# A change to a kernel

A Trainium2 kernel in Tile for eight cores. Each change is traced through the code before it is run; then its result is given, and at the end why.

## The inputs

From the reference program:

~~~python
kernel_name = 'mk_hybrid_d1_jaxref_r8_1ef91c'
~~~

The reference program's inputs, by name, type and shape, before any split over the cores:

~~~text
L0_attn_a_x: bfloat16 [4, 1024, 128]
L0_attn_a_Wq: bfloat16 [128, 128]
L0_attn_a_Wk: bfloat16 [128, 128]
L0_attn_a_Wv: bfloat16 [128, 128]
L0_attn_a_lambda_params: bfloat16 [4]
L0_attn_a_g1: bfloat16 [128]
L0_attn_a_g2: bfloat16 [8]
L0_attn_a_g3: bfloat16 [128]
L0_attn_a_W1: bfloat16 [128, 128]
L0_attn_a_W2: bfloat16 [128, 128]
L0_attn_b_w_qkv: bfloat16 [384, 128]
L0_attn_b_w_out: bfloat16 [128, 128]
L0_attn_b_b_out: bfloat16 [128]
L0_ffn_gate_w: bfloat16 [32, 128]
L0_ffn_gate_up_w: bfloat16 [32, 128, 128]
L0_ffn_down_w: bfloat16 [32, 128, 64]
~~~

## The kernel

This version passes the check below. Parts that the changes do not touch are left out, as marked.

~~~python
import contextlib
import heapq
import numpy as np
import ml_dtypes
from concourse import bass, mybir
F32 = mybir.dt.float32
BF = mybir.dt.bfloat16
HF = mybir.dt.float16
AF = mybir.ActivationFunctionType
OP = mybir.AluOpType
AX = mybir.AxisListType
EPS = float(np.finfo(np.float32).eps)
NEG = -1.0e30
STOP = 0
def input_shard_spec():
    return {"L0_attn_a_x": (("core_a", "core_b"), "hbm", None)}
def _consts():
    p = np.arange(128)
    same = (p[:, None] // 8 == p[None, :] // 8).astype(np.float32)
    mod8 = (p[:, None] % 8 == p[None, :] % 8).astype(np.float32)
    ident = np.eye(128, dtype=np.float32)
    k = np.arange(64)[:, None]
    j = np.arange(128)[None, :]
    ok = np.where(j < 64, j > k, (j - 64) <= k)
    m_in = np.where(ok, 0.0, NEG)
    m_first = np.where(ok & (j >= 64), 0.0, NEG)
    pick = np.zeros((64, 8, 128))
    for u in range(8):
        pick[u, u] = 1.0
    mask = np.concatenate([np.broadcast_to(m_in[:, None], (64, 8, 128)), pick], 0)
    mask0 = np.concatenate([np.broadcast_to(m_first[:, None], (64, 4, 128)), pick[:, 0:4]], 0)
    rm = np.concatenate([np.tile(np.eye(64), (1, 8)), np.zeros((64, 512))], 0)
    hm = np.stack([(p % 32) // 8 == h for h in range(4)], 1).astype(np.float32)
    d = (p % 8)[:, None]
    cols = np.concatenate([np.where(d < 4, 0.125, 0.0), np.where(d >= 4, -0.125, 0.0), hm], 1)
    bf = ml_dtypes.bfloat16
    ca = np.concatenate([ident, same, mod8], 1).astype(bf)
    cm = mask.reshape(128, 1024).astype(bf)
    rm = rm.astype(bf)
    first = np.stack([(mask0 if r % 2 == 0 else mask[:, 0:4]).reshape(128, 512) for r in range(8)], 0).astype(bf)
    mrow = np.stack([m_first if r % 2 == 0 else m_in for r in range(8)] + [m_in], 0).reshape(9, 8192)
    mrow = (mrow == 0.0).astype(bf)
    return ca, cm, first, cols.astype(np.float32), rm, mrow
class Buf:
    def __init__(self, make, tag=None):
        self.make, self.tag, self._t = make, tag, None
        self.reg, self.users, self.left, self.end = {}, 0, 0, 0.0
    @property
    def t(self):
        if self._t is None:
            self._t = self.make()
        return self._t
    def __getitem__(self, i):
        return self.t[i]
class Op:
    __slots__ = ("i", "engs", "fn", "deps", "outs", "bufs", "alloc", "lat", "act", "prio", "left", "ready", "eng", "phase", "xfer")
LAT = {"PE": 200.0, "V": 110.0, "A": 150.0, "G": 110.0, "SP": 0.0}
SELF = {"PE": 0.0, "V": 90.0, "A": 110.0, "G": 60.0, "SP": 0.0}
ACT_SETS = {"exp": ("natural_log_exp_and_others", "exp_and_others"), "ln": ("natural_log_exp_and_others",),
            "gelu": ("gelu_and_others",), "silu": ("silu_and_others",),
            "tanh": ("silu_and_others", "gelu_and_others", "exp_and_others")}
TABLE = 1280.0
class Sched:
    def __init__(self, slots):
        self.ops, self.slots = [], slots
    def add(self, engs, fn, r=(), w=(), alloc=(), lat=0.0, act=None, bias=0.0, phase=0, xfer=None):
        o = Op()
        o.i, o.engs, o.fn, o.alloc, o.lat, o.act, o.prio = len(self.ops), engs, fn, list(alloc), lat, act, bias
        o.deps, o.outs, o.bufs, o.phase, o.xfer = set(), [], set(), phase, xfer
        for acc, wr in [(a, False) for a in r] + [(a, True) for a in w]:
            b, k = acc if isinstance(acc, tuple) else (acc, None)
            o.bufs.add(b)
            b.reg.setdefault(k, [None, []])
            for kk, (lw, rd) in b.reg.items():
                if k is None or kk is None or kk == k:
                    if lw is not None and lw is not o:
                        o.deps.add(lw)
                    if wr:
                        o.deps.update(x for x in rd if x is not o)
            if wr:
                for kk in list(b.reg):
                    if k is None or kk == k:
                        b.reg[kk] = [o, []]
            else:
                b.reg[k][1].append(o)
        for b in alloc:
            b.first = o
        for b in o.bufs:
            b.users += 1
            if b.tag and b.first is not o:
                o.deps.add(b.first)
        self.ops.append(o)
        return o
    def order(self):
# ... lines 95 to 99 left out
        for o in reversed(self.ops):
            c = min(o.engs.values()) + o.lat
            o.prio += c + max((x.prio + (LAT[min(o.engs, key=o.engs.get)]) for x in o.outs), default=0.0)
        free = {e: 0.0 for e in LAT}
        nslot = {t: [0.0] * n for t, n in self.slots.items()}
# ... lines 105 to 110 left out
        phases = [o.phase for o in self.ops if o.act] + [99]
        while pend:
            best = None
            for o in pend:
# ... lines 115 to 170 left out
def kernel(tc, ins, outs):
    nc = tc.nc
    pid = nc.partition_id()
    ca, cm, cfirst, ccol, rm, mrow = _consts()
    ca_d = nc.inline_tensor(ca, name="cst_a")
    cm_d = nc.inline_tensor(cm, name="cst_m")
    cf_d = nc.inline_tensor(cfirst, name="cst_first")
    cc_d = nc.inline_tensor(ccol, name="cst_col")
    rm_d = nc.inline_tensor(rm, name="cst_rm")
    mr_d = nc.inline_tensor(mrow, name="cst_mrow")
    W = lambda n: ins["L0_" + n]
    out = outs[0]
    ENG = {"V": nc.vector, "A": nc.scalar, "G": nc.gpsimd, "PE": nc.tensor, "SP": nc.sync}
    sc = Sched({"x": 4, "m": 2, "acc": 2})
    with contextlib.ExitStack() as es:
        sp = es.enter_context(tc.sbuf_pool(name="sbuf", bufs=1))
        ps = es.enter_context(tc.psum_pool(name="psum", bufs=1))
        dr = es.enter_context(tc.tile_pool(name="dram", bufs=1, space=bass.MemoryType.DRAM))
        cnt = [0]
        rot = {}
        def S(shape, dt, name):
            return Buf(lambda: sp.tile(shape, dt, name=name))
        def T(shape, dt, name, bufs=1):
            lst = rot.setdefault(name, [[], 0])
            k = lst[1] % bufs
            lst[1] += 1
            if len(lst[0]) <= k:
                lst[0].append(S(shape, dt, f"{name}_{k}"))
            return lst[0][k]
        def P(tag="x", dt=F32):
            cnt[0] += 1
            nm = f"ps{cnt[0]}"
            return Buf(lambda: ps.tile([128, 512] if dt == F32 else [128, 1024], dt, name=nm, tag=tag, bufs=sc.slots[tag]), tag)
        def mm(out, lhsT, rhs, n, r, w, start=True, stop=True, alloc=(), f32=False, tp=None):
            kw = {"tile_position": tp} if tp else {}
            sc.add({"PE": max(26.0, n / 1.7 * (4 if f32 else 1)) + 3},
                   lambda e: e.matmul(out(), lhsT=lhsT(), rhs=rhs(), start=start, stop=stop, skip_group_check=True, **kw), r, w, alloc)
        def tr(out, in_, idn, r, w, alloc=(), f32=False):
            sc.add({"PE": 60.0 * (2 if f32 else 1)}, lambda e: e.transpose(out(), in_(), idn()), r, w, alloc)
        def act(out, in_, fn, n, r, w, psum=True, bias=None, scale=1.0, tab=None, phase=0):
            c = (50 if psum else 92) + n * 0.833 + (93 if bias else 0)
            def f(e):
                if bias:
                    e.activation(out(), in_(), fn, bias=bias(), scale=scale)
                else:
                    e.activation(out(), in_(), fn, scale=scale)
            sc.add({"A": c}, f, r, w, act=tab, phase=phase)
        def copy(out, in_, n, r, w, on="VA", rate=1.0, psum=True):
            cost = {"V": 69 + n / 0.96 / rate, "A": (50 if psum else 92) + n * 0.833, "G": 80 + n * 0.75}
            def f(e):
                (e.copy if e is nc.scalar else e.tensor_copy)(out(), in_())
            sc.add({k: cost[k] for k in on}, f, r, w)
        def tt(out, a, b, op, n, r, w, rate=1.0, on="V"):
            cost = {"V": 69 + n / 0.96 / rate, "G": 180 + n * 1.82}
            sc.add({k: cost[k] for k in on}, lambda e: e.tensor_tensor(out(), a(), b(), op), r, w)
        def ts(out, a, s1, s2, op0, op1, n, r, w, rate=1.0, ptr=0):
            sc.add({"V": 69 + n / 0.96 / rate + 60 * ptr},
                   lambda e: e.tensor_scalar(out(), a(), s1() if callable(s1) else s1, s2() if callable(s2) else s2, op0, op1)
                   if op1 is not None else
                   e.tensor_scalar(out(), a(), s1() if callable(s1) else s1, None, op0), r, w)
        def vec(fn, n, r, w, on="V", alloc=()):
            sc.add({on: 69 + n / 0.96}, fn, r, w, alloc)
        xb = S([128, 4, 128], BF, "xb")
        xv = W("attn_a_x")[0].rearrange("(t p) f -> p t f", p=128)
        cat = S([128, 384], BF, "cat")
        wnat = S([128, 9, 128], BF, "wnat")
        lam = S([128, 4], BF, "lam")
        prow = S([1, 4, 128], BF, "prow")
        ccol_t = S([128, 6], F32, "ccol")
        gnat = S([32, 128], BF, "gnat")
        cmt = S([128, 8, 128], BF, "cmt")
        mfirst = S([128, 4, 128], BF, "mfirst")
        rmh = [S([128, 512], BF, f"rmh{i}") for i in range(2)]
        gun = S([128, 16, 2, 128], BF, "gun")
        dnat = S([128, 32, 64], BF, "dnat")
        def dma(q, out, in_, r, w, xfer=50.0, bias=0.0):
            sc.add({q: {"SP": 450.0, "A": 740.0, "G": 520.0}[q]}, lambda e: e.dma_start(out=out(), in_=in_()), r, w, lat=1500.0,
                   xfer=xfer, bias=bias)
        dma("SP", lambda: xb[:, 2:4, :], lambda: xv[:, 2:4, :], [], [(xb, 1)], 370.0, 1e6)
        dma("A", lambda: cat[:], lambda: ca_d[:, :], [], [cat], 280.0, 1e6)
        dma("G", lambda: prow[:, 0, :], lambda: W("attn_a_g1")[:].unsqueeze(0), [], [(prow, 0)], 10.0, 1e6)
        for q, i, nm in (("SP", 1, "Wk"), ("A", 2, "Wv"), ("SP", 0, "Wq")):
            dma(q, lambda i=i: wnat[:, i, :], lambda nm=nm: W("attn_a_" + nm)[:, :], [], [(wnat, i)], 190.0, 8e5 - 1e4 * i)
        dma("SP", lambda: xb[:, 0:2, :], lambda: xv[:, 0:2, :], [], [(xb, 0)], 370.0, 9e5)
        dma("G", lambda: ccol_t[:], lambda: cc_d[:, :], [], [ccol_t], 50.0, 7e5)
        dma("G", lambda: lam[:], lambda: W("attn_a_lambda_params")[:].unsqueeze(0).broadcast_to((128, 4)), [], [lam], 50.0, 8e5)
        dma("G", lambda: prow[:, 1, :].rearrange("o (h d) -> o h d", d=8),
            lambda: W("attn_a_g2")[:].unsqueeze(0).unsqueeze(0).broadcast_to((1, 16, 8)), [], [(prow, 1)], 10.0, 6e5)
        dma("G", lambda: prow[:, 2, :], lambda: W("attn_a_g3")[:].unsqueeze(0), [], [(prow, 2)], 10.0, 5e5)
        for i, nm in ((3, "W1"), (4, "W2")):
            dma("SP", lambda i=i: wnat[:, i, :], lambda nm=nm: W("attn_a_" + nm)[:, :], [], [(wnat, i)], 190.0, 8e5 - 1e4 * i)
        dma("SP", lambda: gnat[:], lambda: W("ffn_gate_w")[:, :], [], [gnat], 50.0, 3e5)
        guv = W("ffn_gate_up_w")[:, :, :].rearrange("(j e) (u c) f -> e c j u f", e=2, u=2)
        for e in range(2):
            for u in range(2):
                dma("SP", lambda e=e, u=u: gun[64 * e:64 * e + 64, :, u, :], lambda e=e, u=u: guv[e][:, :, u, :], [],
                    [(gun, (e, u))], xfer=1460.0, bias=-40000.0)
        dma("SP", lambda: dnat[:], lambda: W("ffn_down_w")[:, :, :].rearrange("e f c -> f e c"), [], [dnat], xfer=2900.0, bias=-50000.0)
        dma("SP", lambda: wnat[:, 5:8, :], lambda: W("attn_b_w_qkv")[:, :].rearrange("(c p) f -> p c f", p=128), [],
            [(wnat, 5), (wnat, 6), (wnat, 7)], xfer=550.0, bias=-60000.0)
        dma("SP", lambda: wnat[:, 8, :], lambda: W("attn_b_w_out")[:, :], [], [(wnat, 8)], xfer=180.0, bias=-60000.0)
        dma("SP", lambda: prow[:, 3, :], lambda: W("attn_b_b_out")[:].unsqueeze(0), [], [(prow, 3)], bias=-60000.0)
        dma("SP", lambda: cmt[:].rearrange("p u f -> p (u f)"), lambda: cm_d[:, :], [], [cmt], xfer=700.0, bias=-60000.0)
        dma("G", lambda: mfirst[:].rearrange("p u f -> p (u f)"), lambda: cf_d[bass.ds(pid, 1), :, :].rearrange("o p f -> (o p) f"),
            [], [mfirst], xfer=370.0, bias=-60000.0)
        for i in range(2):
            dma("SP", lambda i=i: rmh[i][:], lambda: rm_d[:, :], [], [rmh[i]], xfer=370.0, bias=-60000.0)
        ident, same, mod8 = (lambda: cat[:, 0:128]), (lambda: cat[:, 128:256]), (lambda: cat[:, 256:384])
        onesr = S([1, 128], BF, "onesr")
        onesr1 = S([128, 1], BF, "onesr1")
        o128 = S([128, 128], BF, "o128")
        epsr = S([128, 1], F32, "epsr")
        mhalf = S([128, 2], F32, "mhalf")
        for b, v, n in ((onesr, 1.0, 128), (onesr1, 1.0, 1), (o128, 1.0 / 128.0, 128), (epsr, EPS, 1), (mhalf, -0.5, 2)):
            vec(lambda e, b=b, v=v: e.memset(b[:], v), n, [], [b])
        identh = S([128, 128], HF, "identh")
        copy(lambda: identh[:], ident, 128, [cat], [identh], "V", 4.0)
        identf = S([128, 128], F32, "identf")
# ... lines 289 to 293 left out
        blk8 = S([128, 128], BF, "blk8")
        ts(lambda: blk8[:], same, 0.125, None, OP.mult, None, 128, [cat], [blk8], 4.0)
        put = S([128, 8, 128], BF, "put")
        sc.add({"G": 880.0}, lambda e: e.memset(put[:], 0.0), [], [put])
        for d in range(8):
            sc.add({"G": 150.0}, lambda e, d=d: e.tensor_copy(put[:, d, :].rearrange("p (h d) -> p h d", d=8)[:, :, d],
                                                             same().rearrange("p (h d) -> p h d", d=8)[:, :, 0]), [cat], [put])
        every = S([128, 9, 64], HF, "every")
        sc.add({"G": 510.0}, lambda e: e.memset(every[:], 0.0), [], [every])
        vx = S([128, 8, 16, 9], BF, "vx")
        sc.add({"G": 1000.0}, lambda e: e.memset(vx[:], 1.0), [], [vx])
        g28 = S([128, 1], F32, "g28")
        pc2 = P("m")
# ... lines 307 to 309 left out
        copy(lambda: gcol[:, 1:3], lambda: pc2[:, 1:3], 2, [pc2], [(gcol, 1)], "V")
        ts(lambda: g28[:], lambda: gcol[:, 1:2], 0.8, None, OP.mult, None, 1, [(gcol, 1)], [g28])
        lp = S([128, 2], F32, "lp")
        vec(lambda e: e.tensor_tensor(lp[:], lam[:, 0::2], lam[:, 1::2], OP.mult), 2, [lam], [lp])
        le = S([128, 2], F32, "le")
        act(lambda: le[:], lambda: lp[:], AF.Exp, 2, [lp], [le], psum=False, tab="exp")
        lmb = S([128, 1], F32, "lmb")
        vec(lambda e: e.scalar_tensor_tensor(lmb[:], le[:, 0:1], 0.2, le[:, 1:2], OP.add, OP.subtract), 1, [le], [lmb])
        mcol = S([128, 1], F32, "mcol")
        vec(lambda e: e.scalar_tensor_tensor(mcol[:], ccol_t[:, 1:2], lmb[:], ccol_t[:, 0:1], OP.mult, OP.add), 60, [lmb, ccol_t], [mcol])
        msum = S([128, 128], BF, "msum")
        ts(lambda: msum[:], mod8, lambda: mcol[:], None, OP.mult, None, 128, [cat, mcol], [msum], 4.0, 1)
        wT = S([128, 8, 128], BF, "wT")
        wvr = S([128, 8, 128], BF, "wvr")
# ... lines 324 to 327 left out
        def wtr(idx, on="VA"):
            pt = P("x", BF)
            n = len(idx)
            for k, i in enumerate(idx):
                tr(lambda k=k: pt[:, k * 128:(k + 1) * 128], lambda i=i: wnat[:, i, :], ident, [(wnat, i), cat], [pt],
                   [pt] if k == 0 else [])
            copy(lambda: wT[:, idx[0]:idx[0] + n, :], lambda: pt[:, 0:n * 128].rearrange("p (i f) -> p i f", i=n), 128 * n,
                 [pt], [(wT, i) for i in idx], on)
        def late_weights():
            wtr([5, 6, 7])
            wov = S([128, 2, 64], BF, "wov")
            copy(lambda: wov[:].rearrange("p b (a d) -> p b a d", d=8),
                 lambda: wnat[:, 8, :].rearrange("p (a b d) -> p b a d", b=2, d=8), 128, [(wnat, 8)], [wov], "G")
            pt = P("x", BF)
            for i in range(2):
                tr(lambda i=i: pt[0:64, i * 128:(i + 1) * 128], lambda i=i: wov[:, i, :], ident, [wov, cat], [pt],
                   [pt] if i == 0 else [])
            copy(lambda: woT[:], lambda: pt[0:64, 0:256].rearrange("p (i f) -> p i f", i=2), 256, [pt], [woT])
        def gate_weights():
            pt = P("m", BF)
            tr(lambda: pt[:, 0:32], lambda: gnat[:], lambda: ident()[0:32, 0:32], [gnat, cat], [pt], [pt])
            copy(lambda: gwT[:], lambda: pt[:, 0:32], 32, [pt], [gwT])
        def moe_weights():
            gunf = lambda: gun[:].rearrange("p j u c -> p (j u) c")
            guTf = lambda: guT[:].rearrange("p j u c -> p (j u c)")
            dTf = lambda: dT[:].rearrange("p j c -> p (j c)")
            dnf = lambda: dnat[:].rearrange("p (j e) c -> p j (e c)", e=2)
            for src, srct, dst, dstt, nk in ((gunf, gun, guTf, guT, 4), (dnf, dnat, dTf, dT, 2)):
                for k in range(nk):
                    q = P("x", BF)
                    for i in range(8):
                        tr(lambda i=i, k=k, q=q, src=src: q[:, i * 128:(i + 1) * 128], lambda i=i, k=k, src=src: src()[:, 8 * k + i, :],
                           ident, [srct, cat], [q], [q] if i == 0 else [])
                    copy(lambda k=k, dst=dst: dst()[:, 1024 * k:1024 * (k + 1)], lambda q=q: q[:], 1024, [q], [(dstt, k)], "VA", 2.0)
# ... lines 362 to 364 left out
        for i, nm in ((1, "A"), (0, "B")):
# ... lines 366 to 368 left out
        hA, hB = halves
        def norm(s, src, srcr, dst, t, mix=False):
            st, mv, rs = T([128, 6], F32, f"st{s.nm}{t}", 2), T([128, 2], F32, f"mv{s.nm}{t}", 2), T([128, 1], F32, f"rs{s.nm}{t}", 2)
            vec(lambda e: e.bn_stats(st[:], src()), 128, [srcr], [st])
            vec(lambda e: e.bn_aggr(mv[:], st[:]), 4, [st], [mv])
            c0, c1_ = (1.0 + EPS, 1e-5 * EPS) if mix else (1.0, 1e-5)
            ts(lambda: rs[:], lambda: mv[:, 1:2], c0, c1_, OP.mult, OP.add, 1, [mv], [rs])
            sc.add({"G": 510.0}, lambda e: e.tensor_tensor(rs[:], rs[:], mhalf[:, 0:1], OP.pow), [rs, mhalf], [rs])
            ts(lambda: dst[:, t, :], src, lambda: mv[:, 0:1], lambda: rs[:], OP.subtract, OP.mult, 128, [srcr, mv, rs], [(dst, t)], 2.0, 2)
        def a_ln(s):
            xn = T([128, 2, 128], HF, "xn" + s.nm, 2)
            pt = P("m", HF)
            for t in range(2):
                norm(s, lambda t=t: xb[:, 2 * s.i + t, :], (xb, s.i), xn, t, mix=True)
            for t in range(2):
                tr(lambda t=t: pt[:, t * 128:(t + 1) * 128], lambda t=t: xn[:, t, :], lambda: identh[:], [(xn, t), identh], [pt],
                   [pt] if t == 0 else [])
            s.xnT = S([128, 256], HF, "xnTa" + s.nm)
            ts(lambda: s.xnT[:], lambda: pt[:, 0:256], lambda: gcol[:, 0:1], None, OP.mult, None, 256, [pt, (gcol, 0)], [s.xnT], 1.0, 1)
# ... lines 388 to 401 left out
        def prod(s, psrc, other, mode, name, dt):
            o = S([128, 512], dt, name)
            if mode:
                cp = S([128, 512], HF, name + "c")
                copy(lambda: cp[:], lambda: psrc[:], 512, [psrc], [cp], "A")
                tt(lambda: v2(o), lambda: v2(cp), other, OP.mult, 512, [cp, s.r], [o], 2.0, "G" if mode == 2 else "V")
            else:
                tt(lambda: v2(o), lambda: v2(psrc), other, OP.mult, 512, [psrc, s.r], [o])
            return o
# ... lines 411 to 427 left out
        def chan_rms(s, src, srcr, red, redr, name, dt, psum):
            sq = S([128, 256], BF, name + "sq" + s.nm)
            act(lambda: sq[:], src, AF.Square, 256, [srcr], [sq], psum=psum)
            pm = P("m")
            mm(lambda: pm[:, 0:256], red, lambda: sq[:], 256, [sq, redr], [pm], alloc=[pm])
            ln = S([128, 256], F32, name + "ln" + s.nm)
            act(lambda: ln[:], lambda: pm[:, 0:256], AF.Ln, 256, [pm, epsr], [ln], bias=lambda: epsr[:], tab="ln")
            rs = S([128, 256], dt, name + "rs" + s.nm)
            act(lambda: rs[:], lambda: ln[:], AF.Exp, 256, [ln], [rs], psum=False, scale=-0.5, tab="exp")
            return rs
# ... lines 438 to 460 left out
        def m_gate(s, li):
# ... lines 462 to 503 left out
            cD = Buf(lambda: dr.tile([32, 256], BF, name=f"cD{li}{nm}"))
# ... lines 505 to 511 left out
        def m_experts(s, li, dst, evac):
            nm, x, xTb, wB = s.nm, s.x, s.xTb, s.wB
            acc = P("acc")
            for jj in range(8):
                pg, pu = P(), P()
                for u, q in ((0, pg), (1, pu)):
                    for k in range(2):
                        mm(lambda k=k, q=q: q[:, 256 * k:256 * k + 256], lambda jj=jj, k=k, u=u: guT[:, 2 * jj + k, u, :], lambda: xTb[:], 256,
                           [(guT, jj // 2), xTb], [q], alloc=[pg, pu] if (k == 0 and u == 0) else [])
                sg = T([128, 512], HF, "sg" + nm, 3)
                act(lambda sg=sg: sg[:], lambda pg=pg: pg[:], AF.Silu, 512, [pg], [sg], tab="silu", phase=2 + 2 * li)
                hh = T([128, 512], BF, "hh" + nm, 8)
                if jj in evac:
                    uc = T([128, 512], HF, "uc" + nm, 2)
                    copy(lambda uc=uc: uc[:], lambda pu=pu: pu[:], 512, [pu], [uc], "A")
                    tt(lambda hh=hh: hh[:], lambda uc=uc: uc[:], lambda sg=sg: sg[:], OP.mult, 512, [uc, sg], [hh], 2.0)
                else:
                    tt(lambda hh=hh: hh[:], lambda pu=pu: pu[:], lambda sg=sg: sg[:], OP.mult, 512, [pu, sg], [hh])
                h2 = T([128, 512], BF, "h2" + nm, 5)
                tt(lambda h2=h2: h2[:], lambda hh=hh: hh[:], lambda jj=jj: wB[:, 2 * jj:2 * jj + 2, :].rearrange("p j n -> p (j n)"),
                   OP.mult, 512, [hh, (wB, (jj // 4, 0)), (wB, (jj // 4, 1))], [h2], 2.0, "G" if jj in (0, 2, 4) else "V")
                for k in range(2):
                    for t in range(2):
# ... lines 535 to 541 left out
            s.x = dst
        xT = S([128, 576], HF, "xTe")
        kT = S([128, 576], HF, "kT")
        qx = S([128, 8, 4, 64], HF, "qx")
        isq8 = float(1.0 / np.sqrt(8.0))
        halo = S([128, 64], HF, "halo")
        def b_ln(s):
            x = s.x
            xn = T([128, 2, 128], HF, "xn" + s.nm, 2)
            pt = P("m", HF)
            for t in range(2):
                norm(s, lambda t=t: x[:, t, :], (x, t), xn, t)
            for t in range(2):
                tr(lambda t=t: pt[:, t * 128:(t + 1) * 128], lambda t=t: xn[:, t, :], lambda: identh[:], [(xn, t), identh], [pt],
                   [pt] if t == 0 else [])
            c0 = 64 + 256 * s.i
            copy(lambda: xT[:, c0:c0 + 256], lambda: pt[:, 0:256], 256, [pt], [(xT, s.nm)])
            if s.i == 1:
                copy(lambda: halo[:], lambda: pt[:, 192:256], 64, [pt], [halo])
                def f(e):
                    with tc.collective(replica_groups=[list(range(8))], shared_outs=[every[:, 1:9, :]], sems=1) as cc:
                        (recv,) = cc.sems
                        cc.remote_dma_broadcast_einops(every[:, 1:9, :], halo[:], remote_sem=recv, repeat="R p f -> S p R f")
                        cc.wait_inc(recv, 16, acquire=[every[:, 1:9, :]])
                sc.add({"G": 1500.0}, f, [halo], [every], lat=500.0)
        def b_halo():
            vec(lambda e: e.tensor_copy(xT[:, 0:64], every[:, bass.ds(pid, 1), :].rearrange("p o f -> p (o f)")), 64, [every], [(xT, "h")])
            pk = P("m")
            mm(lambda: pk[:, 0:64], lambda: wT[:, 6, :], lambda: xT[:, 0:64], 64, [(wT, 6), (xT, "h")], [pk], alloc=[pk])
            copy(lambda: kT[:, 0:64], lambda: pk[:, 0:64], 64, [pk], [(kT, "h")])
        def b_qk(s):
            c0 = 64 + 256 * s.i
            pq = P("m")
            for i in range(2):
                mm(lambda i=i: pq[:, 256 * i:256 * i + 256], lambda i=i: wT[:, 6 - i, :], lambda: xT[:, c0:c0 + 256], 256,
                   [(wT, 6 - i), (xT, s.nm)], [pq], alloc=[pq] if i == 0 else [])
            copy(lambda: kT[:, c0:c0 + 256], lambda: pq[:, 0:256], 256, [pq], [(kT, s.nm)])
            qs = T([128, 256], HF, "qs" + s.nm)
            copy(lambda: qs[:], lambda: pq[:, 256:512], 256, [pq], [qs])
            s.qs = qs
            for hh in range(4):
                ts(lambda hh=hh: qx[:, 4 * s.i:4 * s.i + 4, hh, :], lambda: qs[:].rearrange("p (b q) -> p b q", b=4),
                   lambda hh=hh: ccol_t[:, 2 + hh:3 + hh], None, OP.mult, None, 256, [qs, ccol_t], [(qx, (s.nm, hh))], 4.0, 1)
        flag = S([1, 1], mybir.dt.int32, "flag")
        LIMIT = float((76.0 * np.sqrt(8.0) / 128.0) ** 8)
        freg = []
        def b_guard():
            gm = S([128, 2, 128], BF, "gd_g")
            pq, pm = S([128, 2, 128], BF, "gd_p"), S([128, 2, 128], BF, "gd_2")
            ev = S([128, 256], F32, "gd_e")
            sm = lambda: same().unsqueeze(1).broadcast_to((128, 2, 128))
            p = P("m")
            for k in range(2):
                mm(lambda k=k: p[:, 128 * k:128 * k + 128], lambda k=k: wT[:, 5 + k, :], lambda k=k: wT[:, 5 + k, :], 128, [(wT, 5 + k)], [p],
                   start=(k == 0), stop=(k == 1), alloc=[p] if k == 0 else [])
            tt(lambda: gm[:], lambda: p[:, 0:256].rearrange("p (k f) -> p k f", k=2), sm, OP.mult, 256, [p, cat], [gm])
            p2 = P("m")
            for k in range(2):
# ... lines 600 to 606 left out
            copy(lambda: ev[:], lambda: p3[:, 0:256], 256, [p3], [ev], "A")
            tt(lambda: pm[:, 0, :], lambda: ev[:, 0:128], lambda: ev[:, 128:256], OP.mult, 128, [ev], [pm], on="G")
            p4 = P("m")
            mm(lambda: p4[:, 0:128], same, lambda: pm[:, 0, :], 128, [pm, cat], [p4], alloc=[p4])
            hs = S([128, 1], F32, "gd_s")
            bad = S([128, 1], BF, "gd_b")
            vec(lambda e: e.tensor_reduce(hs[:], p4[:, 0:128], AX.X, OP.add), 128, [p4], [hs])
            ts(lambda: bad[:], lambda: hs[:], LIMIT, None, OP.is_lt, None, 1, [hs], [bad])
            ts(lambda: bad[:], lambda: bad[:], -1.0, 1.0, OP.mult, OP.add, 1, [bad], [bad])
            p5 = P("m")
            mm(lambda: p5[0:1, 0:1], lambda: bad[:], lambda: onesr1[:], 1, [bad, onesr1], [p5], alloc=[p5])
            copy(lambda: flag[:], lambda: p5[0:1, 0:1], 1, [p5], [flag], "V")
            sc.add({"G": 150.0}, lambda e: freg.append(e.value_load(flag[0:1, 0:1])), [flag], [])
        def b_max(s):
            Kp, Qp = T([64, 8, 128], HF, "fb_k"), T([64, 8, 64], HF, "fb_q")
            Mk = T([64, 8, 128], BF, "fb_m")
            mx, nm = T([64, 64], F32, "fb_x"), T([64, 64], BF, "fb_n")
            qs, rh, i = s.qs, rmh[s.i], s.i
            def body(g):
                ws = gun[0:64, :, :, :].rearrange("p j u c -> p (j u c)").bitcast(F32)
                Sc = ws[:, 0:1024].rearrange("p (q k) -> p q k", q=8)
                Tm = ws[:, 1024:2048].rearrange("p (q k) -> p q k", q=8)
                kD, qD = dr.tile([128, 320], HF, name=f"kD{i}"), dr.tile([128, 256], HF, name=f"qD{i}")
                mD = dr.tile([64, 64], BF, name=f"mD{i}")
                g.dma_start(out=kD[:], in_=kT[:, 256 * i:256 * i + 320])
                g.dma_start(out=qD[:], in_=qs[:])
                for b in range(4):
                    pr = slice(16 * b, 16 * b + 16)
                    g.dma_start(out=Kp[pr, :, :], in_=kD[:].rearrange("(h c) n -> h c n", c=8)[:, :, 64 * b:64 * b + 128])
                    g.dma_start(out=Qp[pr, :, :], in_=qD[:].rearrange("(h c) n -> h c n", c=8)[:, :, 64 * b:64 * b + 64])
                for j in range(8):
                    q8, k8, m8 = slice(8 * j, 8 * j + 8), slice(64 + 8 * j, 72 + 8 * j), slice(1024 * j, 1024 * j + 1024)
                    p0 = 16 if i == 0 else 0
                    if p0:
                        g.dma_start(out=Mk[0:16, :, :].rearrange("p q n -> p (q n)"), in_=mr_d[bass.ds(pid, 1), m8].broadcast_to((16, 1024)))
                    g.dma_start(out=Mk[p0:64, :, :].rearrange("p q n -> p (q n)"), in_=mr_d[8:9, m8].broadcast_to((64 - p0, 1024)))
                    for c in range(8):
                        g.tensor_tensor((Tm if c else Sc), Qp[:, c, q8].unsqueeze(2).broadcast_to((64, 8, 128)),
                                        Kp[:, c, :].unsqueeze(1).broadcast_to((64, 8, 128)), OP.mult)
                        if c:
                            g.tensor_tensor(Sc, Sc, Tm, OP.add)
                    for c in range(8):
                        g.tensor_tensor((Tm[:, :, 0] if c else mx[:, q8]), Qp[:, c, q8], Kp[:, c, k8], OP.mult)
                        if c:
                            g.tensor_tensor(mx[:, q8], mx[:, q8], Tm[:, :, 0], OP.add)
                    g.tensor_tensor(Sc, Sc, mx[:, q8].unsqueeze(2).broadcast_to((64, 8, 128)), OP.subtract)
                    g.tensor_tensor(Sc, Sc, Mk[:], OP.mult)
                    w = 64
                    while w:
                        lo, hi, d = Sc[:, :, 0:w], Sc[:, :, w:2 * w], Tm[:, :, 0:w]
                        g.tensor_tensor(d, hi, lo, OP.subtract)
                        g.tensor_scalar(d, d, 0.0, None, OP.max)
                        g.tensor_tensor(lo, lo, d, OP.add)
                        w //= 2
                    g.tensor_tensor(mx[:, q8], mx[:, q8], Sc[:, :, 0], OP.add)
                g.tensor_scalar(nm[:], mx[:], -1.0, None, OP.mult)
                g.dma_start(out=mD[:], in_=nm[:])
                for t in range(2):
                    for k in range(2):
                        r0 = 16 * (2 * t + k)
                        g.dma_start(out=rh[64 + 4 * t:68 + 4 * t, 256 * k:256 * k + 256],
                                    in_=mD[r0:r0 + 16, :].rearrange("(g h) q -> g (h q)", h=4))
            def f(e):
                with tc.If(freg[0] > 0):
                    body(e)
            sc.add({"G": 200.0}, f, [(kT, z) for z in xreg(4 * i) + xreg(4 * i + 2)] + [qs, mfirst], [rh, Kp, Qp, Mk, gun, mx, nm])
        def xreg(b):
            return {0: ["h", "B"], 4: ["B", "A"]}.get(b, ["B"] if b < 4 else ["A"])
        def b_v(s, bs):
            pv = P("m")
            for i, b in enumerate(bs):
                mm(lambda i=i: pv[:, i * 128:(i + 1) * 128], lambda b=b: xT[:, 64 * b:64 * b + 128], lambda: wT[:, 7, :], 128,
                   [(xT, k) for k in xreg(b)] + [(wT, 7)], [pv], alloc=[pv] if i == 0 else [])
            n = len(bs)
            copy(lambda: vx[:, bs[0]:bs[0] + n, :, 0:8], lambda: pv[:, 0:128 * n].rearrange("p (b h d) -> p b h d", b=n, d=8), 128 * n,
                 [pv], [(vx, b) for b in bs])
        def b_sc(s, b):
            prob = S([128, 4, 2, 256], BF, f"prob{b}")
            pss = [P() for _ in range(4)]
            rh = rmh[s.i]
            def f(e):
                for g in range(4):
                    u = 4 * ((b // 2) % 2) + g
                    if b == 0:
                        e.matmul(pss[g][:, 0:256], lhsT=mfirst[:, u, :], rhs=rh[:, 0:256], start=True, stop=False, skip_group_check=True)
                        e.matmul(pss[g][:, 256:512], lhsT=cmt[:, u, :], rhs=rh[:, 256:512], start=False, stop=False, skip_group_check=True)
                    else:
                        e.matmul(pss[g][:], lhsT=cmt[:, u, :], rhs=rh[:], start=True, stop=False, skip_group_check=True)
                for k in range(2):
                    for g in range(4):
                        e.matmul(pss[g][:, 256 * k:256 * k + 256], lhsT=kT[32 * g:32 * g + 32, 64 * (b + k):64 * (b + k) + 128],
                                 rhs=qx[32 * g:32 * g + 32, b + k, :, :].rearrange("p h q -> p (h q)"),
                                 start=False, stop=(k == 1), tile_position=(32 * g, 0), skip_group_check=True)
            sc.add({"PE": 1700.0}, f, [mfirst, cmt, rh] + [(kT, z) for z in xreg(b) + xreg(b + 1)] + [(qx, (s.nm, h)) for h in range(4)],
                   pss, alloc=pss)
            for g in range(4):
                act(lambda g=g: prob[:, g, :, :].rearrange("p k n -> p (k n)"), lambda g=g: pss[g][:], AF.Exp, 512, [pss[g]], [(prob, g)],
                    scale=isq8, tab="exp", phase=3)
            s.prob[b] = prob
        def b_ctx(s, b):
            t = b // 2 - 2 * s.i
            prob, x = s.prob[b], s.x
            pv = P("acc")
            for g in range(4):
                for k in range(2):
                    for hq in range(2):
                        hp = 2 * g + hq
                        c = 144 * k + 18 * hp
                        mm(lambda c=c: pv[:, c:c + 18], lambda k=k, g=g, hq=hq: prob[:, g, k, 128 * hq:128 * hq + 128],
                           lambda k=k, hp=hp: vx[:, b + k, 2 * hp:2 * hp + 2, :].rearrange("p h d -> p (h d)"), 18,
                           [(prob, g), (vx, b + k)], [pv], g + k + hq == 0, g + k + hq == 5, [pv] if g + k + hq == 0 else [])
            pvv = lambda: pv[:, 0:288].rearrange("p (a e d) -> p a e d", e=2, d=9)
            rc = T([128, 16, 1], F32, "rc", 2)
            vec(lambda e: e.reciprocal(rc[:], pvv()[:, :, 0, 8:9]), 100, [pv], [rc])
            cn = T([128, 2, 64], BF, "cn", 2)
            for e in range(2):
                r0 = slice(64 * e, 64 * e + 64)
                tt(lambda r0=r0: cn[r0, :, :].rearrange("p k (a d) -> p (k a) d", d=8), lambda r0=r0, e=e: pvv()[r0, :, e, 0:8],
                   lambda r0=r0: rc[r0, :, :].broadcast_to((64, 16, 8)), OP.mult, 128, [pv, rc], [(cn, e)])
            pt = P("m", BF)
            for k in range(2):
                tr(lambda k=k: pt[0:64, 128 * k:128 * k + 128], lambda k=k: cn[:, k, :], ident, [cn, cat], [pt], [pt] if k == 0 else [])
            ctxT = T([64, 2, 2, 64], BF, "ctxT", 2)
            copy(lambda: ctxT[:], lambda: pt[0:64, 0:256].rearrange("p (k e q) -> p e k q", k=2, e=2), 256, [pt], [ctxT])
            po = P("m")
            for e in range(2):
                mm(lambda: po[:, 0:128], lambda e=e: ctxT[:, e, :, :].rearrange("p k q -> p (k q)"), lambda e=e: woT[:, e, :], 128,
                   [ctxT, woT], [po], e == 0, False, [po] if e == 0 else [])
            mm(lambda: po[:, 0:128], lambda: onesr[:], lambda: prow[0:1, 3, :], 128, [onesr, (prow, 3)], [po], False, True)
            x3 = s.x3
            tt(lambda: x3[:, t, :], lambda: x[:, t, :], lambda: po[:, 0:128], OP.add, 128, [(x, t), po], [(x3, t)])
        allx = S([128, 2, 8, 256], BF, "allx")
        ov = out[:, :, :].rearrange("a (u i t p) f -> p (a u) i t f", u=2, p=128, i=2)
        def send(s):
            y = s.x
            def f(e):
                with tc.collective(replica_groups=[list(range(8))], shared_outs=[allx[:, s.i, :, :]], sems=1) as cc:
                    (recv,) = cc.sems
                    cc.remote_dma_broadcast_einops(allx[:, s.i, :, :], y[:].rearrange("p t f -> p (t f)"), remote_sem=recv,
                                                   repeat="R p f -> S p R f")
                    cc.wait_inc(recv, 16, acquire=[allx[:, s.i, :, :]])
            sc.add({"G": 1000.0}, f, [y], [(allx, s.i)], lat=4000.0)
            for t in range(2):
                dma("SP", lambda t=t: ov[:, :, s.i, t, :], lambda t=t: allx[:, s.i, :, 128 * t:128 * t + 128], [(allx, s.i)], [], 1450.0)
        def emit():
            res = sc.order()
            print("list schedule: %.1f us" % (sc.finish / 1e3))
            with tc.manual_schedule():
                nc.scalar.preload_act_table_set("natural_log_exp_and_others")
                for o, e in res:
                    if o is None:
                        nc.scalar.preload_act_table_set(e)
                    else:
                        o.fn(ENG[e])
        def stop(k):
            if STOP == k:
                for s in halves:
                    y = S([128, 2, 128], BF, "yy" + s.nm)
                    x = s.x
                    vec(lambda e, x=x, y=y: e.tensor_copy(y[:], x[:]), 256, [x], [y])
                    s.x = y
                    send(s)
                emit()
            return STOP == k
        a_ln(hA)
        a_ln(hB)
        wtr([0, 1])
        ptv = P("x", BF)
        tr(lambda: ptv[:, 0:128], lambda: wnat[:, 2, :], ident, [(wnat, 2), cat], [ptv], [ptv])
        for c in range(2):
            copy(lambda c=c: wvr[:, 4 * c:4 * c + 4, :].rearrange("p d (h e) -> p d h e", e=8),
                 lambda c=c: ptv[:, 0:128].rearrange("p (h d) -> p d h", d=8)[:, 4 * c:4 * c + 4, :].unsqueeze(3).broadcast_to((128, 4, 16, 8)),
                 512, [ptv], [(wvr, c)])
        wtr([3, 4])
# ... lines 781 to 791 left out
            m_gate(s, 0)
            m_experts(s, 0, S([128, 2, 128], F32, "x2" + s.nm), (1, 3, 5, 6))
        if stop(2):
            return
        hA.x3 = S([128, 2, 128], F32, "x3A")
        hB.x3 = S([128, 2, 128], F32, "x3B")
        b_ln(hA)
        b_qk(hA)
        b_v(hA, [5, 6, 7])
        b_max(hA)
        b_sc(hA, 6)
        b_ctx(hA, 6)
        b_ln(hB)
        b_qk(hB)
        b_v(hB, [1, 2, 3, 4])
        b_sc(hA, 4)
        b_ctx(hA, 4)
        hA.x = hA.x3
        b_halo()
        b_v(hB, [0])
        b_max(hB)
        b_sc(hB, 2)
        b_ctx(hB, 2)
        b_sc(hB, 0)
        b_ctx(hB, 0)
        hB.x = hB.x3
        if stop(3):
            return
        for s in halves:
            m_gate(s, 1)
            m_experts(s, 1, S([128, 2, 128], BF, "y" + s.nm), (1, 3, 5, 6))
            send(s)
        emit()
~~~

## The check

Each version is built for the chip and then run in the instruction-level simulator with its race detector on. The run must end, and the outputs must be finite and agree with the reference within bounds. A version can fail by a data race, a semaphore race, a deadlock, NaN or inf, wrong values, a read of memory that it has not written, or a refusal by the build. The simulator fills memory that was never written with NaN and refuses most reads of bytes that still belong to an earlier tile. Tile gives a tile its slot at its first write; tiles of one tag take their slots in the order in which the code first writes them, while other ready work may be reordered; a deadlock over slots is found when the kernel is built.

## Change 1, to the kernel above

~~~diff
--- before.py
+++ after.py
@@ -24,22 +24,22 @@
     ok = np.where(j < 64, j > k, (j - 64) <= k)
     m_in = np.where(ok, 0.0, NEG)
     m_first = np.where(ok & (j >= 64), 0.0, NEG)
-    pick = np.zeros((64, 8, 128))
-    for u in range(8):
-        pick[u, u] = 1.0
-    mask = np.concatenate([np.broadcast_to(m_in[:, None], (64, 8, 128)), pick], 0)
-    mask0 = np.concatenate([np.broadcast_to(m_first[:, None], (64, 4, 128)), pick[:, 0:4]], 0)
+    pick = np.zeros((64, 4, 128))
+    for g in range(4):
+        pick[g, g] = 1.0
+    mask = np.concatenate([np.broadcast_to(m_in[:, None], (64, 4, 128)), pick], 0)
+    mask0 = np.concatenate([np.broadcast_to(m_first[:, None], (64, 4, 128)), pick], 0)
     rm = np.concatenate([np.tile(np.eye(64), (1, 8)), np.zeros((64, 512))], 0)
     hm = np.stack([(p % 32) // 8 == h for h in range(4)], 1).astype(np.float32)
     d = (p % 8)[:, None]
     cols = np.concatenate([np.where(d < 4, 0.125, 0.0), np.where(d >= 4, -0.125, 0.0), hm], 1)
     bf = ml_dtypes.bfloat16
     ca = np.concatenate([ident, same, mod8], 1).astype(bf)
-    cm = mask.reshape(128, 1024).astype(bf)
+    cm = mask.reshape(128, 512).astype(bf)
     rm = rm.astype(bf)
-    first = np.stack([(mask0 if r % 2 == 0 else mask[:, 0:4]).reshape(128, 512) for r in range(8)], 0).astype(bf)
-    mrow = np.stack([m_first if r % 2 == 0 else m_in for r in range(8)] + [m_in], 0).reshape(9, 8192)
-    mrow = (mrow == 0.0).astype(bf)
+    first = np.stack([(mask0 if r % 2 == 0 else mask).reshape(128, 512) for r in range(8)], 0).astype(bf)
+    mrow = np.stack([m_first.T if r % 2 == 0 else m_in.T for r in range(8)] + [m_in.T], 0).astype(bf)
+    hm = np.stack([(p % 32) // 8 == h for h in range(4)], 1).astype(np.float32)
     return ca, cm, first, cols.astype(np.float32), rm, mrow
 class Buf:
     def __init__(self, make, tag=None):
@@ -238,9 +238,9 @@
         prow = S([1, 4, 128], BF, "prow")
         ccol_t = S([128, 6], F32, "ccol")
         gnat = S([32, 128], BF, "gnat")
-        cmt = S([128, 8, 128], BF, "cmt")
+        cmt = S([128, 4, 128], BF, "cmt")
         mfirst = S([128, 4, 128], BF, "mfirst")
-        rmh = [S([128, 512], BF, f"rmh{i}") for i in range(2)]
+        rmh = [S([128, 512], BF, f"rmh{i}") for i in range(4)]
         gun = S([128, 16, 2, 128], BF, "gun")
         dnat = S([128, 32, 64], BF, "dnat")
         def dma(q, out, in_, r, w, xfer=50.0, bias=0.0):
@@ -270,10 +270,10 @@
             [(wnat, 5), (wnat, 6), (wnat, 7)], xfer=550.0, bias=-60000.0)
         dma("SP", lambda: wnat[:, 8, :], lambda: W("attn_b_w_out")[:, :], [], [(wnat, 8)], xfer=180.0, bias=-60000.0)
         dma("SP", lambda: prow[:, 3, :], lambda: W("attn_b_b_out")[:].unsqueeze(0), [], [(prow, 3)], bias=-60000.0)
-        dma("SP", lambda: cmt[:].rearrange("p u f -> p (u f)"), lambda: cm_d[:, :], [], [cmt], xfer=700.0, bias=-60000.0)
+        dma("SP", lambda: cmt[:].rearrange("p u f -> p (u f)"), lambda: cm_d[:, :], [], [cmt], xfer=370.0, bias=-60000.0)
         dma("G", lambda: mfirst[:].rearrange("p u f -> p (u f)"), lambda: cf_d[bass.ds(pid, 1), :, :].rearrange("o p f -> (o p) f"),
             [], [mfirst], xfer=370.0, bias=-60000.0)
-        for i in range(2):
+        for i in range(4):
             dma("SP", lambda i=i: rmh[i][:], lambda: rm_d[:, :], [], [rmh[i]], xfer=370.0, bias=-60000.0)
         ident, same, mod8 = (lambda: cat[:, 0:128]), (lambda: cat[:, 128:256]), (lambda: cat[:, 256:384])
         onesr = S([1, 128], BF, "onesr")
@@ -582,6 +582,7 @@
             for hh in range(4):
                 ts(lambda hh=hh: qx[:, 4 * s.i:4 * s.i + 4, hh, :], lambda: qs[:].rearrange("p (b q) -> p b q", b=4),
                    lambda hh=hh: ccol_t[:, 2 + hh:3 + hh], None, OP.mult, None, 256, [qs, ccol_t], [(qx, (s.nm, hh))], 4.0, 1)
+        allx = S([128, 2, 8, 256], BF, "allx")
         flag = S([1, 1], mybir.dt.int32, "flag")
         LIMIT = float((76.0 * np.sqrt(8.0) / 128.0) ** 8)
         freg = []
@@ -617,59 +618,43 @@
             mm(lambda: p5[0:1, 0:1], lambda: bad[:], lambda: onesr1[:], 1, [bad, onesr1], [p5], alloc=[p5])
             copy(lambda: flag[:], lambda: p5[0:1, 0:1], 1, [p5], [flag], "V")
             sc.add({"G": 150.0}, lambda e: freg.append(e.value_load(flag[0:1, 0:1])), [flag], [])
-        def b_max(s):
-            Kp, Qp = T([64, 8, 128], HF, "fb_k"), T([64, 8, 64], HF, "fb_q")
-            Mk = T([64, 8, 128], BF, "fb_m")
-            mx, nm = T([64, 64], F32, "fb_x"), T([64, 64], BF, "fb_n")
-            qs, rh, i = s.qs, rmh[s.i], s.i
+        def b_max(s, b):
+            Kt, Mk = T([128, 2, 128], HF, "fb_k"), T([128, 2, 64], BF, "fb_m")
+            nm = T([1, 2048], BF, "fb_n")
+            qs, rh, i = s.qs, rmh[b // 2], s.i
             def body(g):
-                ws = gun[0:64, :, :, :].rearrange("p j u c -> p (j u c)").bitcast(F32)
-                Sc = ws[:, 0:1024].rearrange("p (q k) -> p q k", q=8)
-                Tm = ws[:, 1024:2048].rearrange("p (q k) -> p q k", q=8)
-                kD, qD = dr.tile([128, 320], HF, name=f"kD{i}"), dr.tile([128, 256], HF, name=f"qD{i}")
-                mD = dr.tile([64, 64], BF, name=f"mD{i}")
-                g.dma_start(out=kD[:], in_=kT[:, 256 * i:256 * i + 320])
-                g.dma_start(out=qD[:], in_=qs[:])
-                for b in range(4):
-                    pr = slice(16 * b, 16 * b + 16)
-                    g.dma_start(out=Kp[pr, :, :], in_=kD[:].rearrange("(h c) n -> h c n", c=8)[:, :, 64 * b:64 * b + 128])
-                    g.dma_start(out=Qp[pr, :, :], in_=qD[:].rearrange("(h c) n -> h c n", c=8)[:, :, 64 * b:64 * b + 64])
-                for j in range(8):
-                    q8, k8, m8 = slice(8 * j, 8 * j + 8), slice(64 + 8 * j, 72 + 8 * j), slice(1024 * j, 1024 * j + 1024)
-                    p0 = 16 if i == 0 else 0
-                    if p0:
-                        g.dma_start(out=Mk[0:16, :, :].rearrange("p q n -> p (q n)"), in_=mr_d[bass.ds(pid, 1), m8].broadcast_to((16, 1024)))
-                    g.dma_start(out=Mk[p0:64, :, :].rearrange("p q n -> p (q n)"), in_=mr_d[8:9, m8].broadcast_to((64 - p0, 1024)))
-                    for c in range(8):
-                        g.tensor_tensor((Tm if c else Sc), Qp[:, c, q8].unsqueeze(2).broadcast_to((64, 8, 128)),
-                                        Kp[:, c, :].unsqueeze(1).broadcast_to((64, 8, 128)), OP.mult)
-                        if c:
-                            g.tensor_tensor(Sc, Sc, Tm, OP.add)
-                    for c in range(8):
-                        g.tensor_tensor((Tm[:, :, 0] if c else mx[:, q8]), Qp[:, c, q8], Kp[:, c, k8], OP.mult)
-                        if c:
-                            g.tensor_tensor(mx[:, q8], mx[:, q8], Tm[:, :, 0], OP.add)
-                    g.tensor_tensor(Sc, Sc, mx[:, q8].unsqueeze(2).broadcast_to((64, 8, 128)), OP.subtract)
-                    g.tensor_tensor(Sc, Sc, Mk[:], OP.mult)
-                    w = 64
-                    while w:
-                        lo, hi, d = Sc[:, :, 0:w], Sc[:, :, w:2 * w], Tm[:, :, 0:w]
-                        g.tensor_tensor(d, hi, lo, OP.subtract)
-                        g.tensor_scalar(d, d, 0.0, None, OP.max)
-                        g.tensor_tensor(lo, lo, d, OP.add)
-                        w //= 2
-                    g.tensor_tensor(mx[:, q8], mx[:, q8], Sc[:, :, 0], OP.add)
-                g.tensor_scalar(nm[:], mx[:], -1.0, None, OP.mult)
+                flat = lambda t: t.rearrange("p a b c -> p (a b c)").bitcast(F32)
+                Sc, Tm = flat(gun[:].rearrange("p a b c -> p (a b) c").unsqueeze(1)), flat(allx[:])
+                Qc = dnat[:].rearrange("p e c -> p (e c)").bitcast(HF)
+                kD, qD = dr.tile([128, 192], HF, name=f"kD{b}"), dr.tile([128, 128], HF, name=f"qD{b}")
+                mD = dr.tile([1, 2048], BF, name=f"mD{b}")
+                c0 = 64 * b - 256 * i
+                g.dma_start(out=kD[:], in_=kT[:, 64 * b:64 * b + 192])
+                g.dma_start(out=qD[:], in_=qs[:, c0:c0 + 128])
+                for k in range(2):
+                    g.dma_start(out=Kt[:, k, :], in_=kD[:].rearrange("p n -> n p")[64 * k:64 * k + 128, :])
+                    row = mr_d[bass.ds(pid, 1), :, :] if b + k == 0 else mr_d[8:9, :, :]
+                    g.dma_start(out=Mk[:, k, :], in_=row.rearrange("o p q -> (o p) q"))
+                kv = Kt[:].rearrange("p k (h c) -> p k h c", c=8)
+                qv = qD[:].rearrange("(h c) n -> c h n", c=8)
+                r4 = lambda t: t.rearrange("p (k h q) -> p k h q", k=2, q=64)
+                for c in range(8):
+                    for k in range(2):
+                        g.dma_start(out=r4(Qc)[:, k, :, :], in_=qv[c, :, 64 * k:64 * k + 64].unsqueeze(0).broadcast_to((128, 16, 64)))
+                    d = Tm if c else Sc
+                    g.tensor_tensor(r4(d), r4(Qc), kv[:, :, :, c].unsqueeze(3).broadcast_to((128, 2, 16, 64)), OP.mult)
+                    if c:
+                        g.tensor_tensor(Sc, Sc, Tm, OP.add)
+                g.tensor_tensor(r4(Sc), r4(Sc), Mk[:].unsqueeze(2).broadcast_to((128, 2, 16, 64)), OP.add)
+                g.tensor_reduce(Tm[0:1, :], Sc, AX.C, OP.max)
+                g.tensor_scalar(nm[:], Tm[0:1, :], -1.0, None, OP.mult)
                 g.dma_start(out=mD[:], in_=nm[:])
-                for t in range(2):
-                    for k in range(2):
-                        r0 = 16 * (2 * t + k)
-                        g.dma_start(out=rh[64 + 4 * t:68 + 4 * t, 256 * k:256 * k + 256],
-                                    in_=mD[r0:r0 + 16, :].rearrange("(g h) q -> g (h q)", h=4))
+                for k in range(2):
+                    g.dma_start(out=rh[64:68, 256 * k:256 * k + 256], in_=mD[0:1, 1024 * k:1024 * k + 1024].rearrange("o (g f) -> (o g) f", g=4))
             def f(e):
                 with tc.If(freg[0] > 0):
                     body(e)
-            sc.add({"G": 200.0}, f, [(kT, z) for z in xreg(4 * i) + xreg(4 * i + 2)] + [qs, mfirst], [rh, Kp, Qp, Mk, gun, mx, nm])
+            sc.add({"G": 1000.0}, f, [(kT, z) for z in xreg(b) + xreg(b + 1)] + [qs], [rh, Kt, Mk, nm, gun, dnat, allx])
         def xreg(b):
             return {0: ["h", "B"], 4: ["B", "A"]}.get(b, ["B"] if b < 4 else ["A"])
         def b_v(s, bs):
@@ -683,15 +668,14 @@
         def b_sc(s, b):
             prob = S([128, 4, 2, 256], BF, f"prob{b}")
             pss = [P() for _ in range(4)]
-            rh = rmh[s.i]
+            rh = rmh[b // 2]
             def f(e):
                 for g in range(4):
-                    u = 4 * ((b // 2) % 2) + g
                     if b == 0:
-                        e.matmul(pss[g][:, 0:256], lhsT=mfirst[:, u, :], rhs=rh[:, 0:256], start=True, stop=False, skip_group_check=True)
-                        e.matmul(pss[g][:, 256:512], lhsT=cmt[:, u, :], rhs=rh[:, 256:512], start=False, stop=False, skip_group_check=True)
+                        e.matmul(pss[g][:, 0:256], lhsT=mfirst[:, g, :], rhs=rh[:, 0:256], start=True, stop=False, skip_group_check=True)
+                        e.matmul(pss[g][:, 256:512], lhsT=cmt[:, g, :], rhs=rh[:, 256:512], start=False, stop=False, skip_group_check=True)
                     else:
-                        e.matmul(pss[g][:], lhsT=cmt[:, u, :], rhs=rh[:], start=True, stop=False, skip_group_check=True)
+                        e.matmul(pss[g][:], lhsT=cmt[:, g, :], rhs=rh[:], start=True, stop=False, skip_group_check=True)
                 for k in range(2):
                     for g in range(4):
                         e.matmul(pss[g][:, 256 * k:256 * k + 256], lhsT=kT[32 * g:32 * g + 32, 64 * (b + k):64 * (b + k) + 128],
@@ -735,7 +719,6 @@
             mm(lambda: po[:, 0:128], lambda: onesr[:], lambda: prow[0:1, 3, :], 128, [onesr, (prow, 3)], [po], False, True)
             x3 = s.x3
             tt(lambda: x3[:, t, :], lambda: x[:, t, :], lambda: po[:, 0:128], OP.add, 128, [(x, t), po], [(x3, t)])
-        allx = S([128, 2, 8, 256], BF, "allx")
         ov = out[:, :, :].rearrange("a (u i t p) f -> p (a u) i t f", u=2, p=128, i=2)
         def send(s):
             y = s.x
@@ -798,20 +781,22 @@
         b_ln(hA)
         b_qk(hA)
         b_v(hA, [5, 6, 7])
-        b_max(hA)
+        b_max(hA, 6)
         b_sc(hA, 6)
         b_ctx(hA, 6)
         b_ln(hB)
         b_qk(hB)
         b_v(hB, [1, 2, 3, 4])
+        b_max(hA, 4)
         b_sc(hA, 4)
         b_ctx(hA, 4)
         hA.x = hA.x3
+        b_max(hB, 2)
+        b_sc(hB, 2)
+        b_ctx(hB, 2)
         b_halo()
         b_v(hB, [0])
-        b_max(hB)
-        b_sc(hB, 2)
-        b_ctx(hB, 2)
+        b_max(hB, 0)
         b_sc(hB, 0)
         b_ctx(hB, 0)
         hB.x = hB.x3
~~~

### Trace

1. The diff, hunk by hunk.
 - `_consts`: `pick` goes from (64,8,128) to (64,4,128), `cm` from 1024 to 512 columns, `mrow` from (9,8192) 0/1 to (9,128,64) of 0/NEG; `hm` is computed a second time.
 - Tiles: `cmt` becomes [128,4,128]; `rmh` goes from 2 to 4 tiles.
 - Loads: the `cmt` cost figure changes and the `rmh` loop runs 4 times.
 - `allx = S(...)` moves above `b_guard`; the old line is deleted.
 - `b_max(s, b)`: rewritten with keys on partitions. Scratch is `gun`, `allx` and `dnat`; tiles are `fb_k`, `fb_m`, `fb_n`; DRAM tiles are `kD{b}`, `qD{b}`, `mD{b}`.
 - `b_sc`: `rh = rmh[b // 2]`, index `g` in place of `u`.
 - Call order: four `b_max` calls; `b_halo` and `b_v(hB, [0])` follow `b_ctx(hB, 2)`.

2. Constants. `mask` is (64,4,128) stacked on `pick` (64,4,128), giving (128,4,128), which reshapes to (128,512). The `cmt` load flattens 4·128 = 512, so both sides agree. `first` uses `mask` without `[:, 0:4]`, which is already 4 wide, and reshapes to (128,512), giving (8,128,512) as before. The second `hm` is unused because `cols` is already built. `m_in` is (64 queries, 128 keys) and `.T` is (128,64), so nine of them stack to (9,128,64).

3. Does each score matmul still select its own row? `pick[g, g] = 1.0` sits in partition 64+g of `cmt[:, g, :]`. Contracted with `rh`, it adds row 64+g to all 128 keys. With `rm` rows 64 to 127 zero, the term is 0 when the fallback is skipped. For b = 0, 2, 4, 6 the tile is `rmh[0]` to `rmh[3]`, each loaded by its own DMA before `b_sc` reads it. The normal path has the same values as before.

4. Fallback views. `gun` [128,16,2,128] becomes [128,32,128], then [128,1,32,128], then 4096 BF, bitcast to 2048 F32. `allx` is 2·8·256 = 4096 BF, also 2048 F32. `dnat` is 32·64 = 2048 BF, read as 2048 HF. `r4` needs 2·16·64 = 2048, which fits all three.

5. Operand legality. `r4(Sc)` and `Mk[:].unsqueeze(2).broadcast_to((128, 2, 16, 64))` have three free dims, and the Trainium skill's page on DVE operands calls the tensor-tensor layout three 3-D patterns. `kv[:, :, :, c]` is [128,2,16] with steps 128 and 8, then a zero step. All operands are in SBUF, so GpSimd may read them. `g.tensor_reduce(Tm[0:1, :], Sc, AX.C, OP.max)` reduces 128 partitions into [1,2048] F32. The skill's GPSIMD page times a reduce along the partition axis at [128,2048], so the form exists, though the skill does not name `max` for it. No low-precision accumulation arises, since `Sc` and `Tm` are F32.

6. Fallback DMAs. `kD` is [128,192]; its transposed slices `[64 * k:64 * k + 128, :]` are rows 0 to 127 and 64 to 191, both inside 192. `qD` takes `qs[:, c0:c0 + 128]` with c0 = 128, 0, 128, 0 for b = 6, 4, 2, 0, within 256. `kT` columns run 384 to 576 at b = 6 and 0 to 192 at b = 0, within 576. The last copy sends 1024 values as 4×256 to `rh[64:68, ...]`; row g holds heads 4g to 4g+3 by 64 queries, the order of `qx[..., h, q]`.

7. Is the transposed read of `kD` a fault? Its last dim has step 192, so the DMA page's rule gives one descriptor per element: 128·128 = 16,384, or 1,024 data descriptors per engine over 16 engines, plus a completion one. The hang page warns that too many descriptors for the Pool carveout (16 KiB per partition) can hang. At 16 bytes each, one partition's 16 KiB is exactly 1,024. That danger exists only when the body runs, under `with tc.If(freg[0] > 0):`. The flag is the count of `bad` channels exceeding `LIMIT`; a bounded draw leaves it 0. The printed lines do not show the draw, and no printed line shows a build-time refusal of a strided last dim. This remains the open risk.

8. Scratch ownership. `gun` and `dnat` feed `moe_weights`, whose transposes read them into `guT` and `dT`. `m_experts(s, 0, ...)` needs `guT`, so those operations precede `b_max` in program order. `b_max` lists `gun, dnat, allx` as writes, so `Sched.add` puts it after those readers. Nothing printed reads `gun` or `dnat` afterwards, apart from the next `b_max`.

9. Can a peer's broadcast hit `allx` while this core still uses it as `Tm`? `send` writes `(allx, s.i)`, and every `b_max` has a None-key write of `allx`, so the overlap test makes `send` depend on all of them. The collective declares `shared_outs=[allx[:, s.i, :, :]]`, and Tile's collectives send ready signals that peers wait for. A core's signal follows its own earlier accesses of `allx`. `every` has the same shape of history: a memset, then a collective. The new tenant of `allx` is therefore ordered.

10. Names. `allx` is bound before `b_max` is called, and `send` and `stop` see the same binding. `freg[0]` is read when the closure is emitted; the `value_load` has no edge to `b_max`, and `order` and the `b_guard` call are partly left out. `b_max` depends on `kT` of layer b, after a whole expert layer, whereas the guard needs only weights. The earliest `b_max` is still the one for `hA`, with the same kind of inputs.

11. Moved calls. `b_sc(hB, 2)` reads `xreg(2) + xreg(3)` = B, B, columns 128 to 320, written by `b_qk(hB)`. `b_ctx(hB, 2)` reads `vx` 2 and 3, from `b_v(hB, [1, 2, 3, 4])`. Only b = 0 needs `"h"` and `vx` 0, and `b_halo` and `b_v(hB, [0])` precede it. PSUM allocation stays with the list scheduler: `b_sc` takes four "x" tiles of 4 slots and frees them through its Exps, as before.

12. Space per partition. Added: `rmh` 2·1024, `fb_k` 512, `fb_m` 256, `fb_n` 4096. Removed: `cmt` 1024, old `fb_k` 2048, `fb_q` 1024, `fb_m` 2048, `fb_x` 256, `fb_n` 128. The net is 6912 − 6528 = +384 bytes, small.

13. Rewriting `rh` rows 64 to 67 inside the If comes after the `rmh` load and before `b_sc`, through the write entry `rh` and the read in `b_sc`. With four tiles, one block's row update no longer touches another's. `Kt`, `Mk` and `nm` are single tiles reused by four calls, each listed as written, so the calls are chained.

14. Weighing. Shapes, indices, scratch reuse and call order all agree. The riskiest new access is `allx` as scratch before a remote broadcast lands in it; the None-key write entry of `b_max` and the `shared_outs` declaration close it. What stays open is whether the build accepts the one-element-per-descriptor DMA and the partition-axis `max`; a refusal would come before any run. The forecast is a pass, with a build refusal as the main alternative.

Verdict before the run: it passes the check (chance of passing: 57 in 100).

### Result

The version was refused by the build.

~~~text
ValueError: DMA of tensor fb_k_0_1011 needs 16384 descriptors, 1025 per DMA engine including its semaphore entry when spread over all 16 engines; the Pool's descriptor ring holds 1022 data descriptors plus one semaphore entry per engine, so at most 16352 data descriptors in all. One descriptor moves the last dimension of the access pattern, a run of 1 element(s) of 2 bytes, and the other dimensions repeat it 16384 times in total (access pattern [[256, 128], [1, 128], [1, 1]]). Split this dma_start into several smaller ones (along the last dimension for a long row, along the first for many rows).
ant_traceback:   File "test.py", line 542, in test_kernel
_ret = kernel(tc, ins, outs)
File "kernel.py", line 909, in kernel
emit()
File "kernel.py", line 841, in emit
o.fn(ENG[e])
File "kernel.py", line 743, in f
body(e)
File "kernel.py", line 721, in body
g.dma_start(out=Kt[:, k, :], in_=kD[:].rearrange("p n -> n p")[64 * k:64 * k + 128, :])
I-1012:  PL DMACopy wait:S[DMASW0_88]>=16 wait:S[DMASW6_88]>=16 out=[sym_ap(fb_k_0_1011)] in=[sym_ap(kD6_1006)] queue=qPoolDynamic mode=Copy oob_is_err=True cce_op=AluOpType.bypass single_packet=False ant_dge_precooked=False  update:S[DMASW0_88]+=16 layer=timed_kernel
~~~

## Trying a fix

Step 7 counted it: the `Kt[:, k, :]` load from transposed `kD` takes 16384 one-element descriptors, 1025 per engine with the semaphore entry, against 1022 plus one. The build refuses this even inside `tc.If`. Splitting by partitions keeps the layout and cures every block's load.

~~~diff
--- before.py
+++ after.py
@@ -633,5 +633,6 @@
                 g.dma_start(out=qD[:], in_=qs[:, c0:c0 + 128])
                 for k in range(2):
-                    g.dma_start(out=Kt[:, k, :], in_=kD[:].rearrange("p n -> n p")[64 * k:64 * k + 128, :])
+                    for n in (0, 64):
+                        g.dma_start(out=Kt[n:n + 64, k, :], in_=kD[:].rearrange("p n -> n p")[64 * k + n:64 * k + n + 64, :])
                     row = mr_d[bass.ds(pid, 1), :, :] if b + k == 0 else mr_d[8:9, :, :]
                     g.dma_start(out=Mk[:, k, :], in_=row.rearrange("o p q -> (o p) q"))
~~~

Each half has 64·128 = 8192 descriptors, 513 per engine with its semaphore entry, under the ring's limit. The `Qc` loads need 128·16 = 2048 and the other copies far fewer. No SBUF is added. The refusal came before the broadcast products and the partition-axis `max` were built, so a second refusal may be hidden there; otherwise the skipped fallback leaves the normal values unchanged. Chance of passing: 72 in 100.

The patched version passed the check.

The run confirms that two transfers of 64 partitions each satisfy the build and the check; the patched version was not run on a chip. The patch cures the fault, and the tile keeps its layout and values. It gives up no part of the change and costs one more DMA for each half `k`. The forecast's "skipped fallback" rests on a flag value that no printed line shows. The build refused no other printed place; the pass does not show that the fallback's values are right.

## Why change 1 failed

The rule comes from the message: one descriptor moves one run of the last dimension, and a single Pool DMA must fit the descriptor ring on each engine, its semaphore entry included. Before the change, `Kp` and `Qp` were loaded through `"(h c) n -> h c n"`, which keeps `n` last: runs of 128 and 64 elements, 128 descriptors a DMA.

On a chip. The build refuses this version, so no program exists and nothing reaches a chip.

The trace in hindsight. Step 7 reached the deciding line and the right arithmetic, then tied the danger to run time and kept it only as an open risk: "That danger exists only when the body runs". The code shows otherwise: `emit` calls `o.fn(ENG[e])`, and `f` calls `body(e)` while building, so every DMA in it is built. The step's own figure for the carveout, exactly 1,024 entries, left no room for the completion entry it had just counted; that alone should have weighed as a fault. The ring's exact limit stands in no printed line before the message.

Step 9 says "A core's signal follows its own earlier accesses of `allx`" without a line that shows it. The patched version also keeps `allx` as scratch, and it passed the check, though no printed line shows that its `tc.If` body ran there.

To carry over. For a Pool DMA, count one descriptor for each contiguous run of the last dimension, which is one per element where that dimension is transposed or strided, and compare the count per engine with the ring, semaphore entry included. Do this also for a DMA inside a `tc.If` body, since the body is built whether or not it will run.
